# A change to a kernel

A Trainium2 kernel in raw Bass. Each change is traced through the code before it is run; then its result is given, and at the end why.

## The inputs

The reference program's inputs, by name, type and shape:

~~~text
L0_attn_x: float32 [4, 1024, 128]
L0_attn_Wq: float32 [128, 128]
L0_attn_bq: float32 [128]
L0_attn_Wk: float32 [128, 128]
L0_attn_bk: float32 [128]
L0_attn_Wv: float32 [128, 128]
L0_attn_bv: float32 [128]
L0_attn_Wo: float32 [128, 128]
L0_attn_bo: float32 [128]
L0_attn_rel_emb: float32 [32, 16]
L0_ffn_q_node_w: float32 [15, 128]
L0_ffn_q_node_b: float32 [15]
L0_ffn_q_w1: float32 [16, 128, 64]
L0_ffn_q_b1: float32 [16, 64]
L0_ffn_q_w2: float32 [16, 64, 128]
L0_ffn_q_b2: float32 [16, 128]
L0_ffn_k_node_w: float32 [15, 128]
L0_ffn_k_node_b: float32 [15]
L0_ffn_k_w1: float32 [16, 128, 64]
L0_ffn_k_b1: float32 [16, 64]
L0_ffn_k_w2: float32 [16, 64, 128]
L0_ffn_k_b2: float32 [16, 128]
L0_ffn_v_node_w: float32 [15, 128]
L0_ffn_v_node_b: float32 [15]
L0_ffn_v_w1: float32 [16, 128, 64]
L0_ffn_v_b1: float32 [16, 64]
L0_ffn_v_w2: float32 [16, 64, 128]
L0_ffn_v_b2: float32 [16, 128]
L1_attn_Wq: float32 [128, 128]
L1_attn_Wk: float32 [128, 128]
L1_attn_Wv: float32 [128, 128]
L1_ffn_W_r: float32 [128, 128]
L1_ffn_W_k: float32 [128, 128]
L1_ffn_W_v: float32 [128, 128]
L1_ffn_mu_r: float32 [128]
L1_ffn_mu_k: float32 [128]
~~~

## The kernel

This version passes the check below. Parts that the changes do not touch are left out, as marked.

~~~python
from contextlib import ExitStack
import concourse.bass as bass
from concourse import mybir
# ... lines 4 to 10 stand in the diff
T = 1024
D = 128
HEADS = 16
HD = D // HEADS
NT = B * T // P
TPB = T // P
CH = 512
TPC = CH // P
CPB = T // CH
NCH = B * T // CH
EPS = 1e-5
PARTS = 3
SROWS = PARTS * PARTS * HD
MROW = 96
HSZ = PARTS * HD * T
BUCKETS = 32
# ... lines 27 to 31 left out
LEAVES = 16
NODES = 15
DEPTH = 4
LW = 64
FF = 3
HID = LEAVES * LW // P
SELROW = 64
VW = 32
class Mem:
    def __init__(self, nc, ctx, tag):
        self.nc, self.ctx, self.tag = nc, ctx, tag
    def sb(self, name, shape, dt=F32):
        return self.ctx.enter_context(self.nc.sbuf_tensor(f"{self.tag}_{name}", shape, dt))
    def ps(self, name, shape, dt=F32):
        return self.ctx.enter_context(self.nc.psum_tensor(f"{self.tag}_{name}", shape, dt))
    def sem(self, name):
        return self.nc.alloc_semaphore(name=f"{self.tag}_{name}")
class Steps:
    def __init__(self, eng, sem, base=0):
        self.eng, self.sem, self.base, self.n = eng, sem, base, 0
# ... lines 52 to 54 left out
    def settle(self):
        self.eng.wait_ge(self.sem, self.base + self.n)
    def settle_alone(self, passed):
        wait_alone(self.eng, self.sem, self.base + self.n, passed)
def wait_alone(eng, sem, value, passed):
    eng.wait_ge(sem, value)
    eng.sem_inc(passed, 1)
def load_weights(nc, m, g, ins):
    wnat = m.sb("wnat", [P, 7, D])
    nodes_nat = m.sb("nodes_nat", [FF * NODES, D])
# ... lines 65 to 70 left out
    b2f = m.sb("b2f", [P, FF, D])
    b2d = m.sb("b2d", [P, FF, D])
# ... lines 73 to 84 left out
    def bcast(name, parts=P):
# ... lines 86 to 89 left out
        return bass.AP(a.tensor, 0, [[0, parts], [1, n]])
    def column(name):
        return ins[name].rearrange("(d o) -> d o", o=1)
    W_N = len(squares) + FF
    with nc.Block() as block:
        @block.sync
        def _(sp):
            for i, name in enumerate(squares):
                sp.dma_start(wnat[:, i, :], ins[name]).then_inc(loaded_w, 16)
            for f, n in enumerate("qkv"):
                sp.dma_start(nodes_nat[f * NODES:(f + 1) * NODES, :], ins[f"L0_ffn_{n}_node_w"]).then_inc(loaded_w, 16)
            sp.dma_start(rel[:, :], ins["L0_attn_rel_emb"]).then_inc(loaded_misc, 16)
            sp.dma_start(onehot[:, :], ins["bucket_onehot"]).then_inc(loaded_misc, 16)
            x_t = ins["L0_attn_x"].rearrange("b (t p) d -> p (b t) d", p=P)
            for b in range(B):
                sp.dma_start(g["x"][:, b * TPB:(b + 1) * TPB, :], x_t[:, b * TPB:(b + 1) * TPB, :]).then_inc(loaded_x, 16)
            for i, name in enumerate(["L1_attn_Wq", "L1_attn_Wk", "L1_attn_Wv"]):
                sp.dma_start(g["w_c"][:, i, :], ins[name]).then_inc(loaded_x, 16)
            sp.wait_ge(loaded_w, 16 * W_N)
            sp.wait_ge(loaded_x, 16 * (B + 3))
            sp.wait_ge(erow_ready, 2)
            sp.dma_start(g["erow_dram"], erow[:, :]).then_inc(erow_stored, 16)
            sp.wait_ge(erow_stored, 16)
            sp.dma_start(ebrev[:, :, :], bass.AP(g["erow_dram"].tensor, 0, [[1, P], [ERW, HEADS], [1, NEAR]])).then_inc(eb_loaded, 16)
        @block.scalar
        def _(act):
            n = 0
            with nc.allow_non_contiguous_dma(reason="columns of biases, once"):
# ... lines 118 to 121 left out
                for f, nm in enumerate("qkv"):
                    act.dma_start(g["b1"][:, f, :], ins[f"L0_ffn_{nm}_b1"].rearrange("(m l) h -> (l h) m", l=2)).then_inc(loaded_misc, 16)
            act.dma_start(g["bv"][:, :], bcast("L0_attn_bv")).then_inc(loaded_misc, 16)
            act.dma_start(g["bo"][:, :], bcast("L0_attn_bo")).then_inc(loaded_misc, 16)
            for f, nm in enumerate("qkv"):
                act.dma_start(g["node_b"][:, f * NODES:(f + 1) * NODES], bcast(f"L0_ffn_{nm}_node_b")).then_inc(loaded_misc, 16)
                act.dma_start(g["w1"][:, f, :].rearrange("d (l h) -> d l h", l=LEAVES), ins[f"L0_ffn_{nm}_w1"].rearrange("l d h -> d l h")).then_inc(loaded_misc, 16)
                act.dma_start(g["w2"][:, f, :, :], ins[f"L0_ffn_{nm}_w2"].rearrange("(m l) h o -> (l h) m o", l=2)).then_inc(loaded_misc, 16)
            act.wait_ge(zeroed, 1)
            for f, nm in enumerate("qkv"):
                r = SELROW + f * LEAVES
                act.dma_start(b2f[r:r + LEAVES, f, :], ins[f"L0_ffn_{nm}_b2"]).then_inc(loaded_b2, 16)
# ... lines 134 to 136 left out
            act.activation(g["w_a"][:, :, :], psW[:, 0:4, :], ACT.Copy).then_inc(copied, 1)
            act.activation(g["w_d"][:, :, :], psW[:, 4:7, :], ACT.Copy).then_inc(copied, 1)
            act.activation(g["node_wT"][:, :], psN[:, 0:FF * NODES], ACT.Copy).then_inc(copied, 1)
            act.wait_ge(copied, 3)
            for i in range(HEADS // 2):
                act.wait_ge(flipped, i + 1)
                act.activation(g["ebias"][:, 2 * i:2 * i + 2, :].rearrange("p h q -> p (h q)"), psF[i % 2][:, :], ACT.Copy).then_inc(flip_taken, 1)
            act.wait_ge(flip_taken, HEADS // 2)
            act.wait_ge(loaded_misc, 16 * (2 + 7 + 2 + 3 * FF))
        @block.gpsimd
        def _(pool):
# ... lines 148 to 167 left out
            st.did(pool.affine_select(out=g["leafx"][:, :], in_=g["leafx"][:, :], compare_op=ALU.is_ge, fill=0.0, base=0,
                                      pattern=[[1, FF * LEAVES * LW]], channel_multiplier=-LW))
            st.settle()
            st.did(pool.affine_select(out=g["leafx"][:, :], in_=g["leafx"][:, :], compare_op=ALU.is_ge, fill=0.0, base=LW - 1,
                                      pattern=[[-1, FF * LEAVES * LW]], channel_multiplier=LW))
            st.settle()
        @block.vector
        def _(dve):
            dve.memset(b2f[:, :, :], 0.0).then_inc(zeroed, 1)
            st = Steps(dve, split)
            st.did(dve.memset(g["selT"][:, :], 0.0))
            dve.wait_ge(erow_ready, 1)
            dve.memset(erow[:, 0:P - 1], 0.0).then_inc(erow_ready, 1)
            dve.wait_ge(loaded_b2, 16 * FF)
            dve.wait_ge(zeroed, 1)
            for i in range(PARTS):
                src = b2f if i == 0 else b2d
                st.did(dve.tensor_copy(g["b2p"][:, i, :, :], src[:, :, :]))
                st.settle()
                if i < PARTS - 1:
                    st.did(dve.tensor_tensor(b2d[:, :, :], src[:, :, :], g["b2p"][:, i, :, :], ALU.subtract))
                    st.settle()
        @block.tensor
        def _(pe):
            pe.wait_ge(loaded_misc, 16 * (2 + 7 + 2 + 3 * FF))
            pe.matmul(psE[0:HEADS, 0:ERW], rel[:, :], onehot[:, :], start=True, stop=True).then_inc(bias_ready, 1)
            pe.wait_ge(made, 10)
            pe.wait_ge(loaded_w, 16 * W_N)
            for i in range(7):
                pe.transpose(psW[:, i, :], wnat[:, i, :], identf[:, :])
            pe.transpose(psN[:, 0:FF * NODES], nodes_nat[:, :], identf[0:FF * NODES, 0:FF * NODES]).then_inc(transposed, 1)
            pe.wait_ge(eb_loaded, 16)
            for i in range(HEADS // 2):
                if i >= 2:
                    pe.wait_ge(flip_taken, i - 1)
                pe.matmul(psF[i % 2][:, :], flip[:, :], ebrev[:, 2 * i:2 * i + 2, :].rearrange("p h q -> p (h q)"), start=True, stop=True).then_inc(flipped, 1)
def pipeline(eng, stages, count=NCH):
    most = max(lag for _, lag in stages)
# ... lines 206 to 214 left out
    if start < count:
        with eng.Fori(start // 2, count // 2) as pair:
# ... lines 217 to 220 left out
class Norm:
# ... lines 222 to 242 left out
    def scale(self, dve, c, u, transposed, early):
# ... lines 244 to 256 left out
        for t in range(TPC):
            last = dve.tensor_scalar(self.xn[:, u, t, :], self.x[:, c * TPC + t, :], self.mv[:, u, t, 0:1],
                                     self.newton[:, u, 0, t:t + 1], ALU.subtract, ALU.mult)
        last.then_inc(self.xn_ready, 1)
def project_heads(nc, m, g, w, biased):
# ... lines 262 to 266 left out
    psT = [m.ps(f"psT{u}", [P, CH]) for u in range(2)]
    psQK = [m.ps(f"psQK{u}", [P, 2, CH]) for u in range(2)]
    psV = [m.ps(f"psV{u}", [P, TPC, D]) for u in range(2)]
    transposed, xnT_ready = m.sem("transposed"), m.sem("xnT_ready")
    qkv_done, qk_ready, v_taken = m.sem("qkv_done"), m.sem("qk_ready"), m.sem("v_taken")
    hi_ready, rest_ready, mid_ready, lo_ready = m.sem("hi_ready"), m.sem("rest_ready"), m.sem("mid_ready"), m.sem("lo_ready")
# ... lines 273 to 275 left out
    with nc.Block() as block:
        @block.vector
        def _(dve):
            def statistics(c, u, early):
                norm.statistics(dve, c, u)
            def scale(c, u, early):
                norm.scale(dve, c, u, transposed, early)
            def values(c, u, early):
                dve.wait_ge(qkv_done, c + 1)
                v_all = g["v_all"][:, :, :, :].rearrange("p h (c t) e -> p h c t e", t=TPC)
                for t in range(TPC):
                    vout = v_all[:, :, c, t, :]
                    vin = psV[u][:, t, :].rearrange("p (h e) -> p h e", h=HEADS)
                    if biased:
                        last = dve.tensor_tensor(vout, vin, g["bv"][:, :].rearrange("p (h e) -> p h e", h=HEADS), ALU.add)
                    else:
                        last = dve.tensor_copy(vout, vin)
                last.then_inc(v_taken, 1)
            def lows(c, u, early):
                dve.wait_ge(mid_ready, c + 1)
                dve.tensor_tensor(parts[u][:, :, 2, :], rest[:, u], parts[u][:, :, 1, :], ALU.subtract).then_inc(lo_ready, 1)
            pipeline(dve, [(scale, 1), (statistics, 0), (values, 3), (lows, 4)])
        @block.gpsimd
        def _(pool):
            def rests(c, u, early):
                wait_alone(pool, hi_ready, c + 1, passed)
                pool.tensor_tensor(rest[:, u], qk[:, u], parts[u][:, :, 0, :], ALU.subtract).then_inc(rest_ready, 1)
            pipeline(pool, [(rests, 3)])
        @block.scalar
        def _(act):
            def root(c, u, early):
                norm.take_root(act, c, u)
            def turned(c, u, early):
                act.wait_ge(transposed, c + 1)
                if not early:
                    act.wait_ge(qkv_done, c - 1)
                act.activation(xnT[:, u, :], psT[u][:, :], ACT.Copy).then_inc(xnT_ready, 1)
            def highs(c, u, early):
                act.wait_ge(qkv_done, c + 1)
                if not early:
                    act.wait_ge(rest_ready, c - 1)
                for i in range(2):
                    if biased:
                        ins = act.activation(qk[:, u, i, :], psQK[u][:, i, :], ACT.Identity, bias=g["bias_qk"][:, i:i + 1])
                    else:
                        ins = act.activation(qk[:, u, i, :], psQK[u][:, i, :], ACT.Copy, scale=HEAD_SCALE if i == 0 else 1.0)
                ins.then_inc(qk_ready, 1)
                act.wait_ge(qk_ready, c + 1)
                if not early:
                    act.wait_ge(stored[u], (c - u) * (8 * STORES))
                act.activation(parts[u][:, :, 0, :], qk[:, u], ACT.Copy).then_inc(hi_ready, 1)
            def mids(c, u, early):
                act.wait_ge(rest_ready, c + 1)
                act.activation(parts[u][:, :, 1, :], rest[:, u], ACT.Copy).then_inc(mid_ready, 1)
            pipeline(act, [(turned, 1), (root, 0), (highs, 3), (mids, 4)])
        @block.tensor
        def _(pe):
            def turn(c, u, early):
                pe.wait_ge(norm.xn_ready, c + 1)
                if not early:
                    pe.wait_ge(xnT_ready, c - 1)
                for t in range(TPC):
                    last = pe.transpose(psT[u][:, t * P:(t + 1) * P], norm.xn[:, u, t, :], g["identf"][:, :])
                last.then_inc(transposed, 1)
            def project(c, u, early):
                pe.wait_ge(xnT_ready, c + 1)
                if not early:
                    pe.wait_ge(qk_ready, c - 1)
                    pe.wait_ge(v_taken, c - 1)
                for i in range(2):
                    pe.matmul(psQK[u][:, i, :], w[:, i, :], xnT[:, u, :], start=True, stop=True)
                for t in range(TPC):
                    last = pe.matmul(psV[u][:, t, :], xnT[:, u, t * P:(t + 1) * P], w[:, 2, :], start=True, stop=True)
                last.then_inc(qkv_done, 1)
            pipeline(pe, [(turn, 1), (project, 2)])
        @block.sync
        def _(sp):
            def store(part, ready):
                def run(c, u, early):
                    sp.wait_ge(ready, c + 1)
                    at = (c - u) * (HSZ // 2) + u * CH
                    q = bass.AP(g["q_dram"].tensor, at + part * HD * T, [[B * HSZ, HEADS], [T, HD], [1, CH]])
                    sp.dma_start(q, parts[u][:, 0, part, :]).then_inc(stored[u], 16)
                    k = bass.AP(g["k_dram"].tensor, at + part * T, [[B * HSZ, HEADS], [PARTS * T, HD], [1, CH]])
                    sp.dma_start(k, parts[u][:, 1, part, :]).then_inc(stored[u], 16)
                return run
            pipeline(sp, [(store(0, hi_ready), 0), (store(1, mid_ready), 1), (store(2, lo_ready), 1)])
            for u in range(2):
                sp.wait_ge(stored[u], 16 * STORES * NCH // 2)
def attend_heads(nc, m, g, causal):
    SUMMED = TPB // 2
# ... lines 367 to 377 left out
    def columns(kb, h):
        lo = max(h * CH, kb * P) if causal or kb < SUMMED else h * CH
        return lo, (h + 1) * CH
# ... lines 381 to 400 left out
    psO = m.ps("psO", [P, CH])
    psR = psO[0:NMP * TPB, 2 * P:3 * P]
    cleared, pool_ready = m.sem("cleared"), m.sem("pool_ready")
# ... lines 404 to 417 left out
    def program(eng, step):
        for u in range(B):
            step(u, u, u)
        with eng.Fori(1, HEADS - 1) as h:
# ... lines 422 to 425 left out
    with nc.Block() as block:
        @block.sync
        def _(sp):
            sp.wait_ge(cleared, 1)
            def load_s(n, u):
                q = bass.AP(g["q_dram"].tensor, n * HSZ, [[T, PARTS * HD], [0, PARTS], [1, T]])
                sp.dma_start(qS[u][0:SROWS, :], q).then_inc(s_loaded[u], 16)
                k = bass.AP(g["k_dram"].tensor, n * HSZ, [[0, PARTS], [T, HD * PARTS], [1, T]])
# ... lines 434 to 450 left out
            def store_at(n):
                return bass.AP(g["o_dram"].tensor, n * (VW * T), [[2 * P, 4], [T, VW], [1, 2 * P]])
# ... lines 453 to 457 left out
        @block.vector
        def _(dve):
# ... lines 460 to 462 left out
            last.then_inc(cleared, 1)
            def maxima(n, p, static):
# ... lines 465 to 480 left out
                dve.scalar_tensor_tensor(nm[:, p, 1, :], mx[:, p, :], -1.0, nm[:, p, 0, :], ALU.mult, ALU.subtract).then_inc(nm_ready, 1)
# ... lines 482 to 487 left out
        @block.gpsimd
        def _(pool):
# ... lines 490 to 502 left out
            def stage_v(n, p):
                src = g["v_all"][:, :, :, :].rearrange("p h (b t) e -> p (h b) t e", b=B)[:, n, :, :]
                ins = pool.tensor_copy(v_ones[p][:, :, 0:HD], src)
                if not causal:
                    ins = pool.tensor_copy(v_only[p][:, :, 0:HD], src)
                ins.then_inc(v_staged, 1)
            def minus_maxima(n, p, static):
# ... lines 510 to 515 left out
                st.did(pool.tensor_tensor(nm_rest[:, p, :], mx[:, p, :], nm[:, p, 0, :], ALU.subtract))
# ... lines 517 to 519 left out
                pool.tensor_tensor(nm[:, p, 2, :], nm_rest[:, p, :], nm[:, p, 1, :], ALU.subtract).then_inc(nm_ready, 1)
# ... lines 521 to 551 left out
        @block.scalar
        def _(act):
            def take_rows(n, u, static):
                p = u % 2
                act.wait_ge(rows_done, n + 1)
                if static is None or static >= 2:
                    m2 = (u + 2) % B
                    act.wait_ge(r_loaded[m2], (n - 2 - m2 + B) * (16 // B))
                act.activation(mrow[p][:, :], psR, ACT.Copy).then_inc(rows_taken, 1)
            def sum_later(n, k, p, static):
# ... lines 562 to 570 left out
                act.activation(unused[:, before % 2, 0:T - a], psM[k % 2][:, a:T], ACT.Exp, bias=mx[:, p, qb:qb + 1],
# ... lines 572 to 580 left out
            def take_o(n, p, static):
# ... lines 582 to 584 left out
                act.activation(oT[p][:, :], psO[:, 0:2 * P], ACT.Copy).then_inc(o_taken, 1)
# ... lines 586 to 607 left out
        @block.tensor
        def _(pe):
# ... lines 610 to 643 left out
            def values(n, p, kb, static):
# ... lines 645 to 649 left out
                if causal:
                    pe.wait_ge(near_done, n * TPB + kb + 1)
                    for c in range(4):
                        out = psO[c * VW:(c + 1) * VW, 0:2 * P]
# ... lines 654 to 666 left out
                for c in range(4):
                    out = psO[c * VW:(c + 1) * VW, 0:2 * P]
# ... lines 669 to 681 left out
                for c in range(1, 4):
                    pe.matmul(psO[c * VW:(c + 1) * VW, 0:P], ones_only[:, :], probs[p][:, c, c * P:(c + 1) * P],
                              start=False, stop=False, tile_position=(0, c * VW))
                pe.wait_ge(near_done, (n + 1) * TPB)
                for half in range(2):
                    for c in range(4):
                        qb = TPB - 1 - c if half else c
                        last = pe.matmul(psO[c * VW:(c + 1) * VW, half * P:(half + 1) * P], v_only[p][:, qb, :], masked[p][:, qb, :],
                                         start=False, stop=half == 1, tile_position=(0, c * VW))
                last.then_inc(pv_done, 1)
            pe.wait_ge(cleared, 1)
# ... lines 693 to 714 left out
class Gather:
# ... lines 716 to 727 left out
    def divide(self, pool, c, u, att):
        b = c // CPB
# ... lines 730 to 734 left out
    def load(self, sp):
        g, o, r = self.g, self.g["o_dram"].tensor, self.g["r_dram"].tensor
        half = T // 2
        sp.dma_start(self.den[:, :], bass.AP(o, HD * T, [[VW * T, HEADS * B], [half, 2], [1, half]])).then_inc(self.den_loaded, 16)
# ... lines 739 to 741 left out
        sp.dma_start(bass.AP(r, 0, [[half, P], [1, half]]), self.rden[:, :]).then_inc(self.rden_stored, 16)
        sp.wait_ge(self.rden_stored, 16)
        for b in range(B):
            if b >= 2:
                sp.wait_ge(self.att_ready, (b - 1) * CPB)
                self.load_num(sp, b)
            sp.dma_start(self.inv[b % 2][:, :], bass.AP(r, b * T, [[B * T, HEADS], [0, HD], [1, T]])).then_inc(self.loaded[b], 16)
    def load_num(self, sp, b):
        o = self.g["o_dram"].tensor
        sp.dma_start(self.num[b % 2][:, :], bass.AP(o, b * (VW * T), [[B * VW * T, HEADS], [T, HD], [1, T]])).then_inc(self.loaded[b], 16)
def add_projected(nc, m, g):
    norm, gather = Norm(m, g["x"]), Gather(nc, m, g)
    att = m.sb("att", [P, 2, TPC, P])
    xnT_now = m.sb("xnT_now", [P, 2, CH])
    NN = FF * NODES
    score = m.sb("score", [P, TPC, NN])
    bits = m.sb("bits", [P, TPC, NN])
    nbits = m.sb("nbits", [P, TPC, NN])
    way = [m.sb(f"way{i}", [P, TPC, FF, 2 ** (i + 1)]) for i in range(DEPTH - 1)]
    sel = m.sb("sel", [P, 2, TPC, P])
    psY = [m.ps(f"psY{u}", [P, TPC, D]) for u in range(2)]
    psT = [m.ps(f"psT{u}", [P, CH]) for u in range(2)]
    psN = [m.ps(f"psN{u}", [P, TPC, NN]) for u in range(2)]
    psL = m.ps("psL", [P, CH])
# ... lines 766 to 772 stand in the diff
        def _(sp):
            gather.load(sp)
        @block.gpsimd
        def _(pool):
            def bias(c):
                xs = g["x"][:, c * TPC:(c + 1) * TPC, :]
                pool.tensor_tensor(xs, xs, g["bo"][:, :].unsqueeze(1).to_broadcast([P, TPC, D]), ALU.add).then_inc(bias_added, 1)
            def divide(c):
                b, u = c // CPB, c % CPB
                if u == 0:
                    pool.wait_ge(gather.loaded[b], 32)
# ... lines 784 to 789 stand in the diff
            for c in range(NCH):
# ... lines 791 to 796 stand in the diff
            gather.reciprocals(dve)
            def add(c, u, early):
                xs = g["x"][:, bass.ds(c * TPC, TPC), :]
                dve.wait_ge(bias_added, c + 1)
                dve.wait_ge(projected, c + 1)
                dve.tensor_tensor(xs, psY[u][:, :, :], xs, ALU.add).then_inc(added, 1)
                wait_alone(dve, added, c + 1, norm.passed)
                norm.statistics(dve, c, u)
            def scale(c, u, early):
                norm.scale(dve, c, u, transposed, early)
            def route(c, u, early):
                st = Steps(dve, route_steps, c * ROUTE)
                dve.wait_ge(noded, c + 1)
                st.did(dve.tensor_tensor(score[:, :, :], psN[u][:, :, :], g["node_b"][:, :].unsqueeze(1).to_broadcast([P, TPC, NN]), ALU.add))
                st.settle()
                st.did(dve.tensor_scalar(nbits[:, :, :], score[:, :, :], 0.0, None, ALU.is_lt))
# ... lines 813 to 816 left out
                for d in range(DEPTH):
                    lo, w = 2 ** d - 1, 2 ** d
                    for tree in range(FF):
                        if d < DEPTH - 1:
                            out = way[d][:, :, tree, :].rearrange("p t (n s) -> p t n s", s=2)
                        else:
                            a = SELROW + tree * LEAVES
                            out = sel[:, u, :, a:a + LEAVES].rearrange("p t (n s) -> p t n s", s=2)
                        for side, taken in enumerate((nbits, bits)):
                            node = taken[:, :, tree * NODES + lo:tree * NODES + lo + w]
                            if d == 0:
                                last = dve.tensor_copy(out[:, :, :, side], node)
                            else:
                                last = dve.tensor_tensor(out[:, :, :, side], way[d - 1][:, :, tree, :], node, ALU.mult)
                    st.did(last)
                    st.settle()
                assert st.n == ROUTE
                dve.tensor_scalar(sel[:, u, :, 0:FF * LEAVES], sel[:, u, :, SELROW:SELROW + FF * LEAVES], -1.0, None, ALU.add).then_inc(sel_ready, 1)
            pipeline(dve, [(scale, 2), (add, 1), (route, 3)])
        @block.scalar
        def _(act):
            def root(c, u, early):
                norm.take_root(act, c, u)
            def turned(c, u, early):
# ... lines 841 to 848 stand in the diff
            pipeline(act, [(turned, 2), (root, 1), (selected, 4)])
        @block.tensor
        def _(pe):
            def project(c, u, early):
                pe.wait_ge(gather.att_ready, c + 1)
                if not early:
                    pe.wait_ge(added, c - 1)
                for t in range(TPC):
                    last = pe.matmul(psY[u][:, t, :], att[:, u, t, :], g["w_a"][:, 3, :], start=True, stop=True)
                last.then_inc(projected, 1)
            def turn(c, u, early):
                pe.wait_ge(norm.xn_ready, c + 1)
                if not early:
                    pe.wait_ge(xnT_ready, 2 * (c - 1))
                for t in range(TPC):
                    last = pe.transpose(psT[u][:, t * P:(t + 1) * P], norm.xn[:, u, t, :], g["identf"][:, :])
                last.then_inc(transposed, 1)
            def nodes(c, u, early):
                pe.wait_ge(xnT_ready, 2 * c + 1)
                if not early:
                    pe.wait_ge(route_steps, (c - 2) * ROUTE + 1)
                for t in range(TPC):
                    last = pe.matmul(psN[u][:, t, :], xnT_now[:, u, t * P:(t + 1) * P], g["node_wT"][:, :], start=True, stop=True)
                last.then_inc(noded, 1)
            def select(c, u, early):
                pe.wait_ge(sel_ready, c + 1)
                if not (early and isinstance(c, int) and c == 0):
                    pe.wait_ge(sel_taken, c)
                for t in range(TPC):
                    last = pe.transpose(psL[:, t * P:(t + 1) * P], sel[:, u, t, :], g["identf"][:, :])
                last.then_inc(sel_turned, 1)
# ... lines 880 to 922 stand in the diff
                if f == FF - 1:
                    pe.wait_ge(out_taken, c + 1)
                    pe.wait_ge(v_taken, b * CPB + u + 1)
# ... lines 926 to 932 stand in the diff
                c = b * CPB + u + f * NCH
# ... lines 934 to 947 stand in the diff
                    dve.tensor_copy(g["qkT"][:, f, bass.ds(b * T + u * CH, CH)], psO[u][:, :]).then_inc(out_taken, 1)
                else:
                    dve.tensor_copy(vT[:, :], psO[u][:, :]).then_inc(out_taken, 1)
                    dve.wait_ge(v_turned, b * CPB + u + 1)
                    dve.tensor_copy(g["v_tok"][:, bass.ds(b * TPB + u * TPC, TPC), :], psV[:, :].rearrange("p (t d) -> p t d", t=TPC)).then_inc(v_taken, 1)
            rounds(dve, body)
def attend_wide(nc, m, g):
    SC = float(D) ** -0.5
    qs = m.sb("qs", [P, T])
    probs = [m.sb(f"probs{i}", [P, T]) for i in range(2)]
    turned = [m.sb(f"turned{i}", [P, T]) for i in range(2)]
    mx, nmx, den, rden = m.sb("mx", [P, 2]), m.sb("nmx", [P, 2]), m.sb("den", [P, 2]), m.sb("rden", [P, 2])
    psS = [m.ps(f"psS{i}", [P, T]) for i in range(2)]
    psT = m.ps("psT", [P, 2, CH])
    psY = m.ps("psY", [P, CH])
    q_staged, scored, max_taken, shift_ready = m.sem("q_staged"), m.sem("scored"), m.sem("max_taken"), m.sem("shift_ready")
    exp_done, flipped, valued, added, rden_ready = (m.sem(n) for n in ("exp_done", "flipped", "valued", "added", "rden_ready"))
    flip_taken = [m.sem(f"flip_taken{h}") for h in range(2)]
    def batches(eng, body):
        body(0, True)
        with eng.Fori(1, B) as b:
            body(b, False)
    with nc.Block() as block:
        @block.tensor
        def _(pe):
            def score(b, qb, first):
# ... lines 974 to 976 left out
                if not first or qb >= 2:
                    pe.wait_ge(exp_done, n - 1)
                for h in range(2):
                    last = pe.matmul(psS[qb % 2][:, h * CH:(h + 1) * CH], qs[:, qb * P:(qb + 1) * P],
                                     g["qkT"][:, 1, bass.ds(b * T + h * CH, CH)], start=True, stop=True)
                last.then_inc(scored, 1)
            def turn(b, qb, first):
                n = b * TPB + qb
                pe.wait_ge(exp_done, n + 1)
                for h in range(2):
                    if not first or qb:
                        pe.wait_ge(flip_taken[h], n)
                    for k in range(4):
                        kb = 4 * h + k
                        last = pe.transpose(psT[:, h, k * P:(k + 1) * P], probs[qb % 2][:, kb * P:(kb + 1) * P], g["identf"][:, :])
                    last.then_inc(flipped, 1)
            def value(b, qb, first):
                n = b * TPB + qb
                if not first or qb:
# ... lines 996 to 1003 left out
            def body(b, first):
                score(b, 0, first)
                score(b, 1, first)
                for qb in range(TPB):
                    turn(b, qb, first)
                    if qb + 2 < TPB:
                        score(b, qb + 2, first)
                    value(b, qb, first)
            batches(pe, body)
        @block.gpsimd
        def _(pool):
            def body(b, first):
                if not first:
                    pool.wait_ge(scored, b * TPB)
                pool.tensor_copy(qs[:, :], g["qkT"][:, 0, bass.ds(b * T, T)]).then_inc(q_staged, 1)
            batches(pool, body)
        @block.vector
        def _(dve):
            def body(b, first):
                def shift(qb):
# ... lines 1024 to 1028 left out
                    if not first or qb >= 2:
                        dve.wait_ge(exp_done, n - 1)
                    dve.tensor_scalar(nmx[:, p:p + 1], mx[:, p:p + 1], -SC, None, ALU.mult).then_inc(shift_ready, 1)
                def flip(qb):
                    n = b * TPB + qb
                    dve.wait_ge(flipped, 2 * n + 2)
                    dve.tensor_copy(turned[qb % 2][:, CH:T], psT[:, 1, :]).then_inc(flip_taken[1], 1)
                def finish(qb):
                    n = b * TPB + qb
                    p = qb % 2
                    if not first or qb >= 1:
# ... lines 1040 to 1052 left out
            batches(dve, body)
        @block.scalar
        def _(act):
            def body(b, first):
                def exponentials(qb):
                    n = b * TPB + qb
                    p = qb % 2
                    act.wait_ge(shift_ready, n + 1)
                    if not first or qb >= 2:
                        act.wait_ge(flipped, 2 * n - 2)
                        act.wait_ge(rden_ready, n - 1)
                    act.activation(probs[p][:, :], psS[p][:, :], ACT.Exp, bias=nmx[:, p:p + 1], scale=SC,
                                   accum_out=den[:, p:p + 1]).then_inc(exp_done, 1)
                exponentials(0)
                for qb in range(TPB):
                    n = b * TPB + qb
                    act.wait_ge(flipped, 2 * n + 1)
                    if not first or qb >= 2:
                        act.wait_ge(valued, n - 1)
                    act.activation(turned[qb % 2][:, 0:CH], psT[:, 0, :], ACT.Copy).then_inc(flip_taken[0], 1)
                    if qb + 1 < TPB:
                        exponentials(qb + 1)
            batches(act, body)
def finish_layers(nc, m, g, out):
# ... lines 1077 to 1089 left out
    psT = [m.ps(f"psT{u}", [P, CH]) for u in range(2)]
# ... lines 1091 to 1098 left out
    with nc.Block() as block:
        @block.sync
        def _(sp):
            gather.load(sp)
            for c in range(NCH):
                sp.wait_ge(out_ready, c + 1)
                dst = bass.AP(out.tensor, c * (CH * D), [[D, P], [P * D, TPC], [1, D]])
                sp.dma_start(dst, res[:, c % 2, :, :]).then_inc(out_stored[c % 2], 16)
            for u in range(2):
                sp.wait_ge(out_stored[u], 16 * NCH // 2)
        @block.gpsimd
        def _(pool):
            def divide(c, u):
                if u == 0:
                    pool.wait_ge(gather.loaded[c // CPB], 32)
                if c >= 2:
                    pool.wait_ge(att_turned, c - 1)
                gather.divide(pool, c, u, att)
            def squares(c, u):
                pool.wait_ge(relu_done, c + 1)
                if c >= 2:
                    pool.wait_ge(wide_done, c - 1)
                pool.tensor_tensor(kact[:, u, :], krelu[:, u, :], krelu[:, u, :], ALU.mult).then_inc(kact_ready, 1)
            def result(c, u):
                pool.wait_ge(gated_ready, c + 1)
                if c >= 2:
                    pool.wait_ge(out_stored[u], (c // 2) * 16)
                pool.tensor_tensor(res[:, u, :, :], gated[:, u, :].rearrange("p (t d) -> p t d", d=D), g["x"][:, c * TPC:(c + 1) * TPC, :],
                                   ALU.add).then_inc(out_ready, 1)
            for n in range(NCH + 5):
                if n < NCH:
                    divide(n, n % 2)
                if 0 <= n - 4 < NCH:
                    squares(n - 4, n % 2)
                if 0 <= n - 5 < NCH:
                    result(n - 5, (n - 5) % 2)
        @block.vector
        def _(dve):
# ... lines 1137 to 1170 left out
            for n in range(NCH + 5):
                if 0 <= n - 4 < NCH:
                    mixes(n - 4, n % 2)
                if 0 <= n - 3 < NCH:
                    edge(n - 3, (n - 3) % 2)
                if 0 <= n - 5 < NCH:
                    gated_values(n - 5, (n - 5) % 2)
                if 0 <= n - 2 < NCH:
                    norm.scale(dve, n - 2, n % 2, transposed, n - 2 < 2)
                if 0 <= n - 1 < NCH:
                    add(n - 1, (n - 1) % 2)
        @block.scalar
        def _(act):
            def root(c, u, early):
                norm.take_root(act, c, u)
            def turned(c, u, early):
# ... lines 1187 to 1190 left out
                act.activation(xT[u][:, 1:1 + CH], psT[u][:, :], ACT.Copy).then_inc(xT_ready, 1)
            def earlier(c, u, early):
# ... lines 1193 to 1195 left out
                for i in range(2):
                    last = act.activation(prev[:, u, i, :], xT[u][:, 0:CH], ACT.Copy, scale=omm[:, i:i + 1])
                last.then_inc(prev_ready, 1)
            def gates(c, u, early):
# ... lines 1200 to 1202 left out
                act.activation(krelu[:, u, :], psK[:, :], ACT.Relu).then_inc(relu_done, 1)
# ... lines 1204 to 1208 left out
        @block.tensor
        def _(pe):
# ... lines 1211 to 1221 left out
            def turn(c, u, early):
# ... lines 1223 to 1225 left out
                for t in range(TPC):
                    last = pe.transpose(psT[u][:, t * P:(t + 1) * P], norm.xn[:, u, t, :], g["identf"][:, :])
# ... lines 1228 to 1246 left out
def build(nc, ins, out, phases=99):
    ctx = ExitStack()
    with ctx:
        gm = Mem(nc, ctx, "g")
        g = {
# ... lines 1252 to 1254 left out
            "node_wT": gm.sb("node_wT", [P, FF * NODES]), "node_b": gm.sb("node_b", [P, FF * NODES]),
            "bias_qk": gm.sb("bias_qk", [P, 2]), "bv": gm.sb("bv", [P, D]), "bo": gm.sb("bo", [P, D]),
            "mu": gm.sb("mu", [P, 2]), "b1": gm.sb("b1", [P, FF, HID]),
# ... lines 1258 to 1264 left out
        }
        def phase(tag, f, *args):
            with nc.cleanup_on_exit(), ExitStack() as own:
                f(nc, Mem(nc, own, tag), g, *args)
        g["w1"], g["w2"] = gm.sb("w1", [P, FF, LEAVES * LW]), gm.sb("w2", [P, FF, HID, D])
        g["b2p"] = gm.sb("b2p", [P, PARTS, FF, D], BF16)
        g["leafx"] = gm.sb("leafx", [P, FF * LEAVES * LW], BF16)
        g["selT"] = gm.sb("selT", [P, B * T], BF16)
        with ExitStack() as one:
            m1 = Mem(nc, one, "one")
            g["ebias"] = m1.sb("ebias", [P, HEADS, NEAR])
            g["v_all"] = m1.sb("v_all", [P, HEADS, B * TPB, HD])
            phase("setup", load_weights, ins)
            phase("proj1", project_heads, g["w_a"], True)
            phase("heads1", attend_heads, True)
        if phases < 3:
# ... lines 1281 to 1287 stand in the diff
            phase("wide", attend_wide)
        with ExitStack() as three:
            m3 = Mem(nc, three, "three")
            g["v_all"] = m3.sb("v_all", [P, HEADS, B * TPB, HD])
            g["later"] = m3.sb("later", [P, HEADS * B, TPB // 2, 2])
            phase("proj3", project_heads, g["w_c"], False)
            phase("heads3", attend_heads, False)
            phase("finish", finish_layers, out)
def bucket_onehot():
    import numpy as np
    n = np.arange(P + NEAR) - (P - 1)
    near = np.maximum(n, 0)
    exact = BUCKETS // 2
    ratio = np.log(np.maximum(near, 1).astype(np.float32) / np.float32(exact)) / np.float32(np.log(MAX_DIST / exact))
    large = np.minimum(exact + (ratio * np.float32(BUCKETS - exact)).astype(np.int32), BUCKETS - 1)
    bucket = np.where(near < exact, near, large)
    table = (np.arange(BUCKETS)[:, None] == bucket[None, :]).astype(np.float32)
# ... lines 1305 to 1327 left out
~~~

## The check

Each version is built for the chip and then run in the instruction-level simulator with its race detector on. The run must end, and the outputs must be finite and agree with the reference within bounds. A version can fail by a data race, a semaphore race, a deadlock, NaN or inf, wrong values, a read of memory that it has not written, or a refusal by the build. The simulator fills memory that was never written with NaN and refuses most reads of bytes that still belong to an earlier tile.

## Change 1, to the kernel above

~~~diff
--- before.py
+++ after.py
@@ -4,7 +4,7 @@
 ALU = mybir.AluOpType
 ACT = mybir.ActivationFunctionType
 AXX = mybir.AxisListType.X
-F32 = mybir.dt.float32
+F32, F32R = mybir.dt.float32, mybir.dt.float32r
 BF16 = mybir.dt.bfloat16
 P = 128
 B = 4
@@ -766,7 +766,7 @@
     projected, added, bias_added = m.sem("projected"), m.sem("added"), m.sem("bias_added")
     transposed, xnT_ready = m.sem("transposed"), m.sem("xnT_ready")
     noded, sel_ready, sel_turned, sel_taken = m.sem("noded"), m.sem("sel_ready"), m.sem("sel_turned"), m.sem("sel_taken")
-    route_steps, cleared = m.sem("route_steps"), m.sem("cleared")
+    route_steps, cleared, lows_done = m.sem("route_steps"), m.sem("cleared"), m.sem("lows_done")
     ROUTE = 3 + DEPTH
     with nc.Block() as block:
         @block.sync
@@ -784,6 +784,10 @@
                 if c >= 2:
                     pool.wait_ge(projected, c - 1)
                 gather.divide(pool, c, u, att)
+            def low_part(c):
+                pool.wait_ge(xnT_ready, 2 * c + 2)
+                pool.tensor_tensor(g["x_lo"][:, c * CH:(c + 1) * CH], xnT_now[:, c % 2, :], g["x_hi"][:, c * CH:(c + 1) * CH].bitcast(F32),
+                                   ALU.subtract).then_inc(lows_done, 1)
             AHEAD = 4
             for c in range(AHEAD):
                 bias(c)
@@ -791,6 +795,10 @@
                 divide(c)
                 if c + AHEAD < NCH:
                     bias(c + AHEAD)
+                if c >= 3:
+                    low_part(c - 3)
+            for c in range(NCH - 3, NCH):
+                low_part(c)
         @block.vector
         def _(dve):
             dve.memset(sel[:, :, :, :], 0.0).then_inc(cleared, 1)
@@ -841,8 +849,9 @@
                 act.wait_ge(transposed, c + 1)
                 if not early:
                     act.wait_ge(noded, c - 1)
+                    act.wait_ge(lows_done, c - 1)
                 act.activation(xnT_now[:, u, :], psT[u][:, :], ACT.Copy).then_inc(xnT_ready, 1)
-                act.activation(g["xnT_all"][:, bass.ds(c * CH, CH)], psT[u][:, :], ACT.Copy).then_inc(xnT_ready, 1)
+                act.activation(g["x_hi"][:, bass.ds(c * CH, CH)], psT[u][:, :], ACT.Copy).then_inc(xnT_ready, 1)
             def selected(c, u, early):
                 act.wait_ge(sel_turned, c + 1)
                 act.activation(g["selT"][:, bass.ds(c * CH, CH)], psL[:, :], ACT.Copy).then_inc(sel_taken, 1)
@@ -880,43 +889,76 @@
             pipeline(pe, [(project, 0), (turn, 2), (select, 4), (nodes, 2)])
 def trees(nc, m, g):
     NH = 4
-    hid = [m.sb(f"hid{i}", [P, CH]) for i in range(NH)]
+    hid_hi = [m.sb(f"hid_hi{i}", [P, CH], F32R) for i in range(NH)]
+    hid_lo = [m.sb(f"hid_lo{i}", [P, CH], F32R) for i in range(NH)]
+    hid = [m.sb(f"hid{i}", [P, CH]) for i in range(2)]
+    wp = [[[m.sb(f"w{k + 1}{part}{b}", [P, LEAVES * LW], F32R) for part in ("hi", "lo")] for k in range(2)] for b in range(2)]
     vT = m.sb("vT", [P, CH])
     psH = [m.ps(f"psH{i}", [P, CH]) for i in range(2)]
     psO = [m.ps(f"psO{i}", [P, CH]) for i in range(2)]
     psV = m.ps("psV", [P, CH])
     hidden_done, hid_ready, out_done, out_taken = m.sem("hidden_done"), m.sem("hid_ready"), m.sem("out_done"), m.sem("out_taken")
+    lo_ready = m.sem("lo_ready")
+    w_hi = [[m.sem(f"w_hi{f}{k}") for k in range(2)] for f in range(FF)]
+    w_lo = [[m.sem(f"w_lo{f}{k}") for k in range(2)] for f in range(FF)]
     v_turned, v_taken = m.sem("v_turned"), m.sem("v_taken")
     used = m.sem("used")
     LAG = 2
+    def split_weights(eng, f, k):
+        src = g["w1"][:, f, :] if k == 0 else g["w2"][:, f, :, :].rearrange("p m o -> p (m o)")
+        hi, lo = wp[f % 2][k]
+        eng.tensor_copy(hi[:, :], src).then_inc(w_hi[f][k], 1)
+        eng.wait_ge(w_hi[f][k], 1)
+        eng.tensor_tensor(lo[:, :], src, hi[:, :].bitcast(F32), ALU.subtract).then_inc(w_lo[f][k], 1)
     with nc.Block() as block:
-        def rounds(eng, body):
+        def rounds(eng, body, start=None):
             for f in range(FF):
+                if start:
+                    start(f)
                 if f == 0:
                     for u in range(CPB):
                         body(f, 0, u, u == 0)
                 with eng.Fori(1 if f == 0 else 0, B) as b:
                     for u in range(CPB):
                         body(f, b, u, False)
+        @block.gpsimd
+        def _(pool):
+            split_weights(pool, 0, 1)
+            for f in range(1, FF):
+                if f >= 2:
+                    pool.wait_ge(out_done, (f - 1) * NCH)
+                for k in range(2):
+                    split_weights(pool, f, k)
         @block.tensor
         def _(pe):
+            def start(f):
+                for k in range(2):
+                    pe.wait_ge(w_lo[f][k], 1)
             def body(f, b, u, first):
                 c = b * CPB + u + f * NCH
                 toks = bass.ds(b * T + u * CH, CH)
+                (w1_hi, w1_lo), (w2_hi, w2_lo) = wp[f % 2]
                 for i in range(HID + LAG):
                     if i < HID:
                         n = c * HID + i
                         if not first or i >= 2:
                             pe.wait_ge(hid_ready, n - 1)
-                        pe.matmul(psH[i % 2][:, :], g["w1"][:, f, i * P:(i + 1) * P], g["xnT_all"][:, toks], start=True, stop=False)
+                        rows = slice(i * P, (i + 1) * P)
+                        pe.matmul(psH[i % 2][:, :], w1_hi[:, rows], g["x_hi"][:, toks], start=True, stop=False)
+                        pe.matmul(psH[i % 2][:, :], w1_hi[:, rows], g["x_lo"][:, toks], start=False, stop=False)
+                        pe.matmul(psH[i % 2][:, :], w1_lo[:, rows], g["x_hi"][:, toks], start=False, stop=False)
                         a = (f * LEAVES + 2 * i) * LW
                         pe.matmul(psH[i % 2][:, :], g["leafx"][:, a:a + P], g["selT"][:, toks], start=False, stop=True).then_inc(hidden_done, 1)
                     if i >= LAG:
                         j = i - LAG
+                        rows = slice(j * P, (j + 1) * P)
                         pe.wait_ge(hid_ready, c * HID + j + 1)
                         if j == 0 and not (first or (isinstance(b, int) and b == 0 and f == 0)):
                             pe.wait_ge(out_taken, c - 1)
-                        pe.matmul(psO[u][:, :], g["w2"][:, f, j, :], hid[j % NH][:, :], start=j == 0, stop=False).then_inc(used, 1)
+                        pe.matmul(psO[u][:, :], w2_hi[:, rows], hid_hi[j % NH][:, :], start=j == 0, stop=False)
+                        pe.matmul(psO[u][:, :], w2_lo[:, rows], hid_hi[j % NH][:, :], start=False, stop=False)
+                        pe.wait_ge(lo_ready, c * HID + j + 1)
+                        pe.matmul(psO[u][:, :], w2_hi[:, rows], hid_lo[j % NH][:, :], start=False, stop=False).then_inc(used, 1)
                 for part in range(PARTS):
                     last = pe.matmul(psO[u][:, :], g["b2p"][:, part, f, :], g["selT"][:, toks], start=False, stop=part == PARTS - 1)
                 last.then_inc(out_done, 1)
@@ -926,7 +968,7 @@
                     for t in range(TPC):
                         last = pe.transpose(psV[:, t * P:(t + 1) * P], vT[:, t * P:(t + 1) * P], g["identf"][:, :])
                     last.then_inc(v_turned, 1)
-            rounds(pe, body)
+            rounds(pe, body, start)
         @block.scalar
         def _(act):
             def body(f, b, u, first):
@@ -934,14 +976,27 @@
                 for i in range(HID):
                     n = c * HID + i
                     act.wait_ge(hidden_done, n + 1)
+                    if not first or i >= 2:
+                        act.wait_ge(lo_ready, n - 1)
                     if not first or i >= NH:
                         act.wait_ge(used, n - NH + 1)
-                    act.activation(hid[i % NH][:, :], psH[i % 2][:, :], ACT.Relu, bias=g["b1"][:, f, i:i + 1]).then_inc(hid_ready, 1)
+                    act.activation(hid[i % 2][:, :], psH[i % 2][:, :], ACT.Relu, bias=g["b1"][:, f, i:i + 1])
+                    act.activation(hid_hi[i % NH][:, :], psH[i % 2][:, :], ACT.Relu, bias=g["b1"][:, f, i:i + 1]).then_inc(hid_ready, 1)
             rounds(act, body)
         @block.vector
         def _(dve):
             dve.sem_inc(v_taken, 1)
+            split_weights(dve, 0, 0)
             def body(f, b, u, first):
+                c = b * CPB + u + f * NCH
+                for i in range(HID):
+                    n = c * HID + i
+                    dve.wait_ge(hid_ready, n + 1)
+                    if not first or i >= NH:
+                        dve.wait_ge(used, n - NH + 1)
+                    dve.tensor_tensor(hid_lo[i % NH][:, :], hid[i % 2][:, :], hid_hi[i % NH][:, :].bitcast(F32), ALU.subtract).then_inc(lo_ready, 1)
+                outputs(f, b, u)
+            def outputs(f, b, u):
                 c = b * CPB + u + f * NCH
                 dve.wait_ge(out_done, c + 1)
                 if f < FF - 1:
@@ -1281,7 +1336,7 @@
             return
         with ExitStack() as two:
             m2 = Mem(nc, two, "two")
-            g["xnT_all"] = m2.sb("xnT_all", [P, B * T])
+            g["x_hi"], g["x_lo"] = m2.sb("x_hi", [P, B * T], F32R), m2.sb("x_lo", [P, B * T], F32R)
             g["qkT"], g["v_tok"] = m2.sb("qkT", [P, 2, B * T]), m2.sb("v_tok", [P, NT, D])
             phase("route", add_projected)
             phase("trees", trees)
~~~

### Trace

1. Hunks in order.
 - `F32R` is named.
 - Route phase: semaphore `lows_done`. Pool gains `low_part(c)`, which reads `xnT_now[:, c % 2]` and `x_hi` and writes `x_lo`, called three chunks late.
 - ACT `turned`: extra wait on `lows_done`; its second write goes to `x_hi`.
 - Trees buffers: `hid_hi`, `hid_lo` (4 each, F32R), `hid` cut to 2, `wp` (8 F32R tiles of 1024), semaphores `lo_ready`, `w_hi`, `w_lo`; helper `split_weights`; `rounds` takes `start`; a Pool block appears.
 - PE: three float32r matmuls replace each fp32 one, in psH and in psO.
 - ACT writes `hid` and `hid_hi`; DVE writes `hid_lo` before `outputs`.
 - build: `x_hi`, `x_lo` replace `xnT_all`.

2. Writers before readers in route. ACT increments `xnT_ready` twice per chunk, after `xnT_now` and after `x_hi`. `pool.wait_ge(xnT_ready, 2 * c + 2)` is therefore both writes of chunk c: for c=0 it is 2, for c=7 it is 16. Calls are c-3 for c=3..7, giving chunks 0..4, then `range(NCH - 3, NCH)` gives 5, 6, 7. With NCH = 4*1024/512 = 8, all eight slices of `x_lo` are written once.

3. Can `xnT_now[u]` be overwritten while Pool still reads it? `turned(c)` waits `lows_done >= c - 1`, which means low parts 0..c-2 are complete. At c=2 the value is 1, chunk 0; at c=7 it is 6, chunk 5. The former reader, PE `nodes`, is still covered by `noded`. The slot is protected, the early trips being the first two uses of the two slots, as `project`'s own guard on psY implies.

4. Does that close a cycle? Pool at trip c has issued divide up to c, then blocks on chunk c-3. PE turns c-3 at its step c-1, after `project(c-1)`, which needs only divide(c-1). DVE scales c-3 at step c-1 ahead of that step's add and route; the previous step's add(c-3) needs `projected` c-2 and the bias, issued up to c+4. ACT's `turned(c-3)` needs `lows_done` c-4, chunk c-5, which Pool did two trips earlier. For c=3 chunk 0 is early and needs none. For c=7, chunk 4 needs low part 2, done at trip 5. The tail: chunk 7 needs low part 5, issued two calls before low part 7. No printed edge runs back to a later divide. Inner lines of `Norm` and `Gather` are left out, but they are unchanged.

5. Weight splits. For f=0 DVE splits w1 and Pool splits w2; for f=1, 2 Pool splits both. In `split_weights` the low part waits on `w_hi[f][k]` before reading `hi`, so the cross-core and same-engine read hazards are covered. PE's `start(f)` waits `w_lo[f][k]` for both k, and the low part was issued only after hi completed, so both tiles are ordered. Each semaphore is incremented once by one engine; there is no ambiguous increment.

6. `wp[f % 2]` at f=2 reuses f=0's tiles. Pool waits `out_done >= (2 - 1) * NCH` = 8. `out_done` is attached to the last matmul of each chunk; the Trainium skill's TensorEngine page states that matmuls start and complete in program order, so count 8 means all reads of f=0's tiles are over. f=1 writes untouched tiles. PE cannot start f=2 before `w_lo[2][k]`, and Pool's wait needs only f=0's chunks. No cycle.

7. Hidden ring, n = 8c + i. psH[i % 2] at n waits `hid_ready >= n - 1`, so n-2 has been read. ACT now reads the bank twice and increments on the second activation only. ScalarE is a strict FIFO, and the second activation reads the same bank later, so could the increment precede the first's write of `hid`? `highs` in the passing code relies on one increment after two activations, and the engine writes its results in sequence; the skill does not give a separate overlap rule for ACT writes to different tiles. The consumer waits on the later instruction, so this remains a small risk rather than a finding.

8. Slots by hand:
 - `hid[i % 2]`: at n=2, `lo_ready >= 1` means DVE finished n=0; at n=8 it is 7, so n=6 is finished.
 - `hid_hi[i % NH]`: at n=4, `used >= 1`, attached to the third psO matmul of n=0, after both matmuls that read hi. DVE's read of n=0 was covered by `lo_ready >= 3`.
 - `hid_lo[i % NH]`: DVE at n=4 waits `used >= 1`.
 HID = 8 is a multiple of 4 and of 2, so i and n pick the same slots. At the last n = 191, `used >= 188` names n=187. PE reads `hid_hi` after `hid_ready` j+1 and `hid_lo` after `lo_ready` j+1. All accesses are ordered.

9. Deadlock in trees? PE at i=2 of chunk 0 issues hidden 2 (needs `hid_ready` 1), then needs `lo_ready` 1, which DVE gives after `hid_ready` 1. At i=6 hidden 6 needs `hid_ready` 5; ACT n=4 needs `used` 1 and `lo_ready` 3, and `used` 1 was issued at i=2. At i=8, 9 only the tail is left. `outputs` then waits `out_done` c+1, reached without further DVE work since all eight lows are issued first. In chunk c+1 PE may fill three hiddens while DVE copies out; ACT's third waits `lo_ready`, which DVE resumes to give. For f=2 PE waits `out_taken` c+1, DVE then waits `v_turned`, PE turns: one direction at each point. `v_taken` starts at 1 by `sem_inc`. No cycle.

10. psO and zero regions. The group opens with `start=j == 0` on `w2_hi` and closes at the last b2p part; psO[u] has its own bank, so no other `first_mm` clears it. psH opens on `w1_hi` × `x_hi` and closes on the bf16 leaf matmul, as before. Banks: psH 2, psO 2, psV 1 of 8. ACT reads psH[i % 2] while PE writes the other bank, and the wait of step 7 keeps them apart.

11. Operand legality. Each float32r matmul pairs F32R with F32R, 128 rows, 128 columns, 512 moving columns. Every F32R tile is written under an F32R output: `x_hi` and `hid_hi` by ACT, `x_lo` by Pool, `hid_lo` by DVE, `wp` by Pool or DVE. Residual reads use `.bitcast(F32)`, same width. Pool touches SBUF only. The Trainium skill does not say whether Pool rounds on a float32r write; no printed line is refused for it.

12. Values. hi*hi + hi*lo + lo*hi drops only lo*lo, a second-order term. `w2`'s flattening makes `rows` j equal to `w2[:, f, j, :]`, and `w1` rows i match the old slice. `hid` and `hid_hi` come from the same psH and bias, so the residual is consistent. Routing still uses fp32 `xnT_now`, so leaf choices do not move.

13. Space in trees, from printed names and the evident x (16384): small g tiles about 23.5 KB in decimal with x, w1+w2+b2p+leafx+selT 41216, x_hi+x_lo+qkT+v_tok 81920, trees 8192+8192+4096+32768+2048 = 55296. About 202000 bytes against the skill's usable ≈208 KiB (212992). Around 11 KB stay free for the left-out g lines, so the total cannot be finally formed but nothing printed exceeds it.

14. Weighing: no unordered access, cycle or missing writer was found. The riskiest new access is ACT's rewrite of `hid[i % 2]` under DVE's subtraction, closed by `act.wait_ge(lo_ready, n - 1)`; the reuse of `wp[0]` is closed by the `out_done` wait. Residual doubt lies in builder rules for float32r on Pool and the unseen SBUF bytes. A pass is expected.

Verdict before the run: it passes the check (chance of passing: 80 in 100).

### Result

The version passed the check.

## Why change 1 passed

A near version failed with a semaphore race:

~~~text
SemaphoreRace: Pool (I-4777) increments semaphore 105:trees_w_hi0 from 1 to 2 and is not ordered after DVE (I-6221)'s wait for it >= 1, which can be met by DVE (I-6219) (incremented it to 1) and also by this update: on hardware the wait may pass after either.
~~~

From that version to this one:

~~~diff
--- before.py
+++ after.py
@@ -900,6 +900,6 @@
     hidden_done, hid_ready, out_done, out_taken = m.sem("hidden_done"), m.sem("hid_ready"), m.sem("out_done"), m.sem("out_taken")
     lo_ready = m.sem("lo_ready")
-    w_hi = [m.sem(f"w_hi{k}") for k in range(2)]
-    w_lo = [m.sem(f"w_lo{k}") for k in range(2)]
+    w_hi = [[m.sem(f"w_hi{f}{k}") for k in range(2)] for f in range(FF)]
+    w_lo = [[m.sem(f"w_lo{f}{k}") for k in range(2)] for f in range(FF)]
     v_turned, v_taken = m.sem("v_turned"), m.sem("v_taken")
     used = m.sem("used")
@@ -908,7 +908,7 @@
         src = g["w1"][:, f, :] if k == 0 else g["w2"][:, f, :, :].rearrange("p m o -> p (m o)")
         hi, lo = wp[f % 2][k]
-        eng.tensor_copy(hi[:, :], src).then_inc(w_hi[k], 1)
-        eng.wait_ge(w_hi[k], f + 1)
-        eng.tensor_tensor(lo[:, :], src, hi[:, :].bitcast(F32), ALU.subtract).then_inc(w_lo[k], 1)
+        eng.tensor_copy(hi[:, :], src).then_inc(w_hi[f][k], 1)
+        eng.wait_ge(w_hi[f][k], 1)
+        eng.tensor_tensor(lo[:, :], src, hi[:, :].bitcast(F32), ALU.subtract).then_inc(w_lo[f][k], 1)
     with nc.Block() as block:
         def rounds(eng, body, start=None):
@@ -934,5 +934,5 @@
             def start(f):
                 for k in range(2):
-                    pe.wait_ge(w_lo[k], f + 1)
+                    pe.wait_ge(w_lo[f][k], 1)
             def body(f, b, u, first):
                 c = b * CPB + u + f * NCH
~~~

The easiest place to break was the hand-over of the split weights, because two engines split them. DVE runs `split_weights(dve, 0, 0)` while Pool, after `split_weights(pool, 0, 1)`, goes on to round 1, whose only guard `if f >= 2:` does not apply. The line that keeps this right is `w_hi = [[m.sem(f"w_hi{f}{k}") for k in range(2)] for f in range(FF)]`, with its twin for `w_lo`: each semaphore has one increment, so a wait for 1 has one meaning.

The near version had `w_hi[k]`, shared by all rounds. Its message names Pool raising `trees_w_hi0` from 1 to 2, unordered after DVE's wait for 1. That is Pool's round-1 `hi` copy of w1 against DVE's round-0 wait; on a chip either increment could meet it, and DVE could subtract a `hi` not yet written (not run). `pe.wait_ge(w_lo[k], f + 1)` likely carried the same ambiguity for k = 0; the message does not name it. The rule, that a wait must not be reachable through an increment that it did not count and that is ordered neither after the wait nor after the increments it counted, fits the message.

For round 2, `pool.wait_ge(out_done, (f - 1) * NCH)`, a wait for 8, protects the reused tiles.

The trace in hindsight. The forecast was right. Step 5 decided it: "Each semaphore is incremented once by one engine; there is no ambiguous increment", which recounts correctly for every round and both parts. It does not say that Pool's round 1 runs unguarded beside DVE's round 0, the reason why this matters. One statement is too strong: step 4 says that `project(c-1)` "needs only divide(c-1)", but `project` also has `pe.wait_ge(added, c - 1)`, here a wait for c-2. DVE's add(c-3), which the same step traces, meets that wait, so the step's conclusion stands.

Step 7 rested on a guess about two ACT writes under one increment, step 13 on left-out tiles, and step 4 partly on unprinted lines of `Norm` and `Gather`. The pass settles for the checker the doubts about float32r writes by Pool, SBUF space and the single increment in step 7.

To carry over. When one-time work is split over two engines and repeated per round, check that each semaphore counts increments of one engine, or that the later round's increment is ordered after the earlier round's wait or after the increments which that wait counts; without such an order, a count shared over rounds lets the wrong engine meet the wait.
